# A change to a kernel

A Trainium2 kernel in raw Bass. Each change is traced through the code before it is run; then its result is given, and at the end why.

## The inputs

From the reference program:

~~~python
kernel_name = 'mk_cond_resid_d2_seqx_r8_5cfb20'
~~~

The reference program's inputs, by name, type and shape:

~~~text
x: float32 [32, 32, 256]
itok_B_0_7: int32 [32]
L0_cond_weights: float32 [8, 32, 32]
L1_cond_Wg: float32 [256, 1024]
L1_cond_Wu: float32 [256, 1024]
L1_cond_Wd: float32 [1024, 256]
L1_cond_Ag: float32 [8, 256, 16]
L1_cond_Bg: float32 [8, 16, 1024]
L1_cond_Au: float32 [8, 256, 16]
L1_cond_Bu: float32 [8, 16, 1024]
L1_cond_Ad: float32 [8, 1024, 16]
L1_cond_Bd: float32 [8, 16, 256]
~~~

## The kernel

This version passes the check below.

~~~python
from contextlib import ExitStack
import concourse.bass as bass
from concourse import mybir
F32 = mybir.dt.float32
F32R = mybir.dt.float32r
I32 = mybir.dt.int32
ALU = mybir.AluOpType
ACT = mybir.ActivationFunctionType
AX = mybir.AxisListType
ENG = mybir.EngineType
def cond_resid_kernel(nc, x, idx, w0, Wg, Wu, Wd, A_in, B_all, A_down, out):
    S, C, D = x.shape
    N, R2, BW = B_all.shape
    R = R2 // 2
    I = Wg.shape[1]
    P = 128
    SG = P // C
    G = S // SG
    K = D // P
    CH = 512
    NC = I // CH
    T = CH // P
    KK = NC * T
    Q = G * NC
    LR = SG * R
    WX = 2 * LR + D
    assert 2 * LR == P and SG * C == P and 2 * R == C and BW == 2 * I + D
    with ExitStack() as ctx:
        def sb(name, shape, dt=F32):
            return ctx.enter_context(nc.sbuf_tensor(name, shape, dt))
        def sem(name):
            return ctx.enter_context(nc.semaphore(name))
        def bank(name):
            return ctx.enter_context(nc.psum_tensor(name, [P, 512], F32))
        idx_i = sb("idx_i", [P, S], I32)
        idx_f = sb("idx_f", [P, G, SG])
        own = sb("own", [P, 2 * SG])
        idx_own = sb("idx_own", [P, G])
        n_row = sb("n_row", [P, N])
        act_warm = sb("act_warm", [P, 1])
        onehot = sb("onehot", [P, G, N])
        idx_sel = sb("idx_sel", [P, G, SG])
        ident = sb("ident", [P, P])
        w0_rep = sb("w0_rep", [P, C, N])
        w0_own = sb("w0_own", [P, G, C])
        w0_diag = sb("w0_diag", [P, G, SG, C])
        x_sb = sb("x_sb", [P, G, D])
        x1 = sb("x1", [P, G, K, P])
        xT = sb("xT", [P, G, 4, P])
        xs_hi = sb("xs_hi", [P, 2, 4, P], F32R)
        xs_lo = sb("xs_lo", [P, 2, 4, P], F32R)
        a_raw = sb("a_raw", [P, 2, N, K, R])
        a_grp = sb("a_grp", [P, 2, K, 2, SG, R])
        xa = sb("xa", [P, 2, 2, SG, 2, R])
        w_raw = sb("w_raw", [P, NC, 2, K, CH])
        w_hi = sb("w_hi", [P, 2, K, I], F32R)
        w_lo = sb("w_lo", [P, 2, K, I], F32R)
        row = sb("row", [P, 1], I32)
        row_bit = sb("row_bit", [P, 1], I32)
        is_lo = sb("is_lo", [P, 1])
        sign_lo = sb("sign_lo", [P, 1])
        b_raw = sb("b_raw", [P, 2, 2 * I])
        bd_raw = sb("bd_raw", [P, 2, D])
        b_grp = sb("b_grp", [P, 2, 2 * I], F32R)
        bd_grp = sb("bd_grp", [P, 2, D], F32R)
        ad_raw = sb("ad_raw", [P, N, KK, R])
        ad_hl = sb("ad_hl", [P, N, 2, KK, R], F32R)
        wd_raw = sb("wd_raw", [P, NC, T, D])
        wdx = sb("wdx", [P, 2, KK, WX], F32R)
        sg = sb("sg", [P, 2, CH])
        h = sb("h", [P, 2, T, P])
        hT_hi = sb("hT_hi", [P, 2, T, P], F32R)
        hT_lo = sb("hT_lo", [P, 2, T, P], F32R)
        xd = sb("xd", [P, SG, 2, R])
        xd_hi = sb("xd_hi", [P, P], F32R)
        xd_lo = sb("xd_lo", [P, P], F32R)
        out_sb = sb("out_sb", [P, 2, D])
        w0_prod = sg
        gate_ps = [bank(f"gate_ps{i}") for i in range(2)]
        up_ps = [bank(f"up_ps{i}") for i in range(2)]
        y_ps = [bank(f"y_ps{i}") for i in range(2)]
        hT_ps = bank("hT_ps")
        xdT_ps = bank("xdT_ps")
        l0_ps, x1T_ps, a_ps, xaT_ps = gate_ps, up_ps, y_ps, [hT_ps, xdT_ps]
        idx_in = sem("idx_in")
        w0_in = sem("w0_in")
        x_in = [sem(f"x_in{i}") for i in range(G // 2)]
        a_in = sem("a_in")
        wg_in = [sem(f"wg_in{c}") for c in range(NC)]
        wu_in = [sem(f"wu_in{c}") for c in range(NC)]
        ad_in = sem("ad_in")
        wd_in = sem("wd_in")
        b_raw_in = [sem(f"b_raw_in{i}") for i in range(2)]
        bd_raw_in = [sem(f"bd_raw_in{i}") for i in range(2)]
        b_gate_hi_ready = sem("b_gate_hi_ready")
        b_gate_ready = sem("b_gate_ready")
        b_up_hi_ready = sem("b_up_hi_ready")
        b_up_ready = sem("b_up_ready")
        bd_hi_ready = sem("bd_hi_ready")
        bd_grp_ready = sem("bd_grp_ready")
        row_ready = sem("row_ready")
        consts_ready = sem("consts_ready")
        out_sent = [sem(f"out_sent{i}") for i in range(2)]
        dve_step = sem("dve_step")
        ident_step = sem("ident_step")
        ident_ready = sem("ident_ready")
        n_row_ready = sem("n_row_ready")
        diag_zeroed = sem("diag_zeroed")
        w0_own_ready = sem("w0_own_ready")
        diag_ready = sem("diag_ready")
        l0_done = sem("l0_done")
        x1_ready = sem("x1_ready")
        x1T_done = sem("x1T_done")
        x1T_ready = sem("x1T_ready")
        a_grp_ready = sem("a_grp_ready")
        a_done = sem("a_done")
        xa_ready = sem("xa_ready")
        xaT_done = sem("xaT_done")
        xaT_ready = sem("xaT_ready")
        split_hi = sem("split_hi")
        split_lo = sem("split_lo")
        xs_hi_ready = sem("xs_hi_ready")
        xs_lo_ready = sem("xs_lo_ready")
        ad_grp_ready = sem("ad_grp_ready")
        gate_done = sem("gate_done")
        up_done = sem("up_done")
        silu_ready = sem("silu_ready")
        h_ready = sem("h_ready")
        hT_done = sem("hT_done")
        hT_hi_ready = sem("hT_hi_ready")
        hT_lo_ready = sem("hT_lo_ready")
        down_done = sem("down_done")
        xd_ready = sem("xd_ready")
        xdT_done = sem("xdT_done")
        xd_hi_ready = sem("xd_hi_ready")
        xd_lo_ready = sem("xd_lo_ready")
        y_done = sem("y_done")
        out_ready = sem("out_ready")
        def w_chunk(mat, c, arrived):
            cols = slice(c * CH, (c + 1) * CH)
            return (w_raw[:, c, mat], w_hi[:, mat, :, cols], w_lo[:, mat, :, cols], (arrived, 16))
        WD = slice(LR, LR + D)
        splits = [
            w_chunk(0, 0, wg_in[0]),
            w_chunk(1, 0, wu_in[0]),
            w_chunk(0, 1, wg_in[1]),
            w_chunk(1, 1, wu_in[1]),
            (ad_raw[:], ad_hl[:, :, 0], ad_hl[:, :, 1], (ad_in, 16)),
            (wd_raw[:, 0], wdx[:, 0, 0:T, WD], wdx[:, 1, 0:T, WD], (wd_in, 16)),
            (wd_raw[:, 1], wdx[:, 0, T:KK, WD], wdx[:, 1, T:KK, WD], (wd_in, 16)),
        ]
        W_SPLIT, AD_SPLIT, WD_SPLIT = {(0, 0): 1, (1, 0): 2, (0, 1): 3, (1, 1): 4}, 5, (6, 7)
        SPLIT_AT = {5: [0], 6: [1], 9: [2], 10: [3, 4]}
        STEPS = G + 3
        B_AT, XS_AT = 7, 8
        def by_tile(ap):
            return ap.rearrange("q (p k) -> q k p", k=K)
        def rank_cols(g):
            return slice(0, LR) if g % 2 == 0 else slice(D, D + LR)
        def out_cols(g):
            return slice(LR, LR + D) if g % 2 == 0 else slice(0, D)
        tok = x.rearrange("(g s) c d -> (s c) g d", g=G)
        out_tok = out.rearrange("(g s) c d -> g (s c) d", g=G)
        block = ctx.enter_context(nc.Block())
        def load_x(eng, i):
            eng.dma_start(x_sb[:, 2 * i:2 * i + 2], tok[:, 2 * i:2 * i + 2]).then_inc(x_in[i], 16)
        def load_w(eng, c):
            for m, (W, arrived) in enumerate(((Wg, wg_in), (Wu, wu_in))):
                eng.dma_start(w_raw[:, c, m], W.rearrange("(p k) i -> p k i", k=K)[:, :, c * CH:(c + 1) * CH]
                              ).then_inc(arrived[c], 16)
        @block.sync
        def _(sp):
            sp.dma_start(idx_i[:], idx.partition_broadcast(P)).then_inc(idx_in, 16)
            sp.dma_start(w0_rep[:], w0).then_inc(w0_in, 16)
            for i in range(2, G // 2):
                load_x(sp, i)
            load_w(sp, 0)
            sp.wait_ge(idx_in, 16)
            def gather_b(g):
                _, ns = nc.values_load_multi_w_load_instructions(
                    idx_i[0:1, SG * g:SG * (g + 1)], engines=[ENG.SP], min_val=0, max_val=N - 1,
                    skip_runtime_bounds_check_because="adapter indices are 0..N-1")
                if g >= 2:
                    sp.wait_ge(b_up_ready, g - 1)
                for s in range(SG):
                    rows = B_all[bass.ds(ns[s], 1), :, 0:2 * I].rearrange("a r i -> (a r) i")
                    sp.dma_start(b_raw[s * C:(s + 1) * C, g % 2], rows).then_inc(b_raw_in[g % 2], 16)
                if g == 0:
                    load_w(sp, 1)
                    sp.dma_start(ad_raw[:], A_down).then_inc(ad_in, 16)
                    sp.dma_start(wd_raw[:].rearrange("p c t d -> p c (t d)"),
                                 Wd.rearrange("(c p t) d -> p c (t d)", c=NC, t=T)).then_inc(wd_in, 16)
                if g >= 2:
                    sp.wait_ge(bd_grp_ready, g - 1)
                for s in range(SG):
                    rows = B_all[bass.ds(ns[s], 1), :, 2 * I:BW].rearrange("a r i -> (a r) i")
                    sp.dma_start(bd_raw[s * C:(s + 1) * C, g % 2], rows).then_inc(bd_raw_in[g % 2], 16)
            def store(g):
                sp.wait_ge(out_ready, g + 1)
                sp.dma_start(out_tok[g], out_sb[:, g % 2]).then_inc(out_sent[g % 2], 16)
            gather_b(0)
            gather_b(1)
            for g in range(G):
                if g + 2 < G:
                    gather_b(g + 2)
                if g >= 2:
                    store(g - 2)
            store(G - 2)
            store(G - 1)
            for b in range(2):
                sp.wait_ge(out_sent[b], 16 * (G // 2))
        @block.gpsimd
        def _(pool):
            pool.memset(ident[:], 0.0).then_inc(ident_step, 1)
            pool.wait_ge(ident_step, 1)
            pool.affine_select(out=ident[:], in_=ident[:], compare_op=ALU.not_equal, fill=1.0, base=0,
                               pattern=[[-1, P]], channel_multiplier=1).then_inc(ident_ready, 1)
            pool.memset(w0_diag[:], 0.0).then_inc(diag_zeroed, 1)
            pool.iota(row[:], pattern=[[0, 1]], base=0, channel_multiplier=1).then_inc(row_ready, 1)
            pool.wait_ge(idx_in, 16)
            pool.wait_ge(a_in, 16)
            def adapters(g):
                _, ns = nc.values_load_multi_w_load_instructions(
                    idx_i[0:1, SG * g:SG * (g + 1)], engines=[ENG.Pool], min_val=0, max_val=N - 1,
                    skip_runtime_bounds_check_because="adapter indices are 0..N-1")
                return ns
            for g in range(G):
                ns = adapters(g)
                if g >= 2:
                    pool.wait_ge(a_done, g - 1)
                for s in range(SG):
                    last = pool.tensor_copy(
                        a_grp[:, g % 2, :, :, s, :],
                        a_raw[:, :, bass.ds(ns[s], 1), :, :].rearrange("p m a k r -> p k (m a) r"))
                last.then_inc(a_grp_ready, 1)
            pool.wait_ge(split_hi, AD_SPLIT)
            pool.wait_ge(split_lo, AD_SPLIT)
            for g in range(G):
                ns = adapters(g)
                at = 0 if g % 2 == 0 else LR + D
                if g >= 2:
                    pool.wait_ge(down_done, NC * (g - 1))
                for s in range(SG):
                    last = pool.tensor_copy(
                        wdx[:, :, :, at + s * R:at + (s + 1) * R].rearrange("p l t r -> p (l t) r"),
                        ad_hl[:, bass.ds(ns[s], 1)].rearrange("p a l t r -> p (a l t) r"))
                last.then_inc(ad_grp_ready, 1)
        @block.scalar
        def _(act):
            load_x(act, 0)
            act.dma_start(a_raw[:], A_in).then_inc(a_in, 16)
            load_x(act, 1)
            act.wait_ge(n_row_ready, 1)
            act.activation(act_warm[:], n_row[:, 0:1], ACT.Silu)
            act.wait_ge(diag_zeroed, 1)
            for i in range(G // 2):
                act.wait_ge(w0_own_ready, i + 1)
                gs = slice(2 * i, 2 * i + 2)
                for s in range(SG):
                    rows = slice(s * C, (s + 1) * C)
                    last = act.activation(w0_diag[rows, gs, s, :], w0_own[rows, gs, :], ACT.Copy)
                last.then_inc(diag_ready, 1)
            def x1T_out(g):
                act.wait_ge(x1T_done, g + 1)
                act.activation(xT[:, g, 0:K], x1T_ps[g % 2][:, 0:K * P].rearrange("p (k t) -> p k t", k=K),
                               ACT.Copy).then_inc(x1T_ready, 1)
            def xaT_out(g):
                act.wait_ge(xaT_done, g + 1)
                act.activation(xT[:, g, K:K + 2], xaT_ps[g % 2][:, 0:2 * P].rearrange("p (m t) -> p m t", m=2),
                               ACT.Copy).then_inc(xaT_ready, 1)
            def weight_hi(i):
                raw, hi, _, (arrived, count) = splits[i]
                act.wait_ge(arrived, count)
                act.activation(hi, raw, ACT.Copy).then_inc(split_hi, 1)
            def group_hi(g):
                act.wait_ge(x1T_ready, g + 1)
                act.wait_ge(xaT_ready, g + 1)
                if g >= 2:
                    act.wait_ge(up_done, NC * (g - 1))
                act.activation(xs_hi[:, g % 2], xT[:, g], ACT.Copy).then_inc(xs_hi_ready, 1)
            def b_hi(g, mat):
                act.wait_ge(b_raw_in[g % 2], 16 * SG * (g // 2 + 1))
                if g == 0:
                    act.wait_ge(consts_ready, 2)
                if g >= 2:
                    act.wait_ge((gate_done, up_done)[mat], NC * (g - 1))
                cols = slice(mat * I, (mat + 1) * I)
                act.activation(b_grp[:, g % 2, cols], b_raw[:, g % 2, cols], ACT.Copy, scale=sign_lo[:]
                               ).then_inc((b_gate_hi_ready, b_up_hi_ready)[mat], 1)
            def bd_hi(g):
                act.wait_ge(bd_raw_in[g % 2], 16 * SG * (g // 2 + 1))
                if g >= 2:
                    act.wait_ge(y_done, g - 1)
                act.activation(bd_grp[:, g % 2], bd_raw[:, g % 2], ACT.Copy, scale=sign_lo[:]).then_inc(bd_hi_ready, 1)
            for t in range(STEPS):
                if 1 <= t <= G:
                    x1T_out(t - 1)
                if 3 <= t:
                    xaT_out(t - 3)
                if t == B_AT:
                    b_hi(0, 0)
                    b_hi(0, 1)
                if t == XS_AT:
                    group_hi(0)
                for i in SPLIT_AT.get(t, []):
                    weight_hi(i)
            def silu(q):
                act.wait_ge(gate_done, q + 1)
                if q >= 2:
                    act.wait_ge(h_ready, q - 1)
                act.activation(sg[:, q % 2], gate_ps[q % 2][:], ACT.Silu).then_inc(silu_ready, 1)
            def hidden_hi(q):
                act.wait_ge(hT_done, q + 1)
                if q >= 2:
                    act.wait_ge(down_done, q - 1)
                act.activation(hT_hi[:, q % 2], hT_ps[:].rearrange("p (t n) -> p t n", t=T),
                               ACT.Copy).then_inc(hT_hi_ready, 1)
            def rank_hi(g):
                act.wait_ge(xdT_done, g + 1)
                if g >= 1:
                    act.wait_ge(y_done, g)
                act.activation(xd_hi[:], xdT_ps[:, 0:P], ACT.Copy).then_inc(xd_hi_ready, 1)
            for q in range(Q + 1):
                g, c = q // NC, q % NC
                if q < Q:
                    silu(q)
                if q >= 1:
                    hidden_hi(q - 1)
                if c == 0 and g + 1 < G:
                    group_hi(g + 1)
                if c == 1 and g >= 1:
                    rank_hi(g - 1)
                if q == 0:
                    weight_hi(5)
                if q == 1:
                    weight_hi(6)
                    bd_hi(0)
                if q < Q and g + 1 < G:
                    b_hi(g + 1, c)
                if c == 1 and g + 1 < G:
                    bd_hi(g + 1)
            rank_hi(G - 1)
        @block.tensor
        def _(pe):
            def l0(g):
                if g % 2 == 0:
                    pe.wait_ge(diag_ready, g // 2 + 1)
                    pe.wait_ge(x_in[g // 2], 16)
                if g >= 2:
                    pe.wait_ge(x1_ready, g - 1)
                pe.matmul(l0_ps[g % 2][:, 0:D], w0_diag[:, g].rearrange("p s c -> p (s c)"), x_sb[:, g],
                          start=True, stop=True).then_inc(l0_done, 1)
            def x1_turn(g):
                if g == 0:
                    pe.wait_ge(ident_ready, 1)
                pe.wait_ge(x1_ready, g + 1)
                if g >= 2:
                    pe.wait_ge(x1T_ready, g - 1)
                for k in range(K):
                    mm = pe.transpose(x1T_ps[g % 2][:, k * P:(k + 1) * P], x1[:, g, k], ident[:])
                mm.then_inc(x1T_done, 1)
            def rank_in(g):
                pe.wait_ge(x1T_ready, g + 1)
                pe.wait_ge(a_grp_ready, g + 1)
                if g >= 2:
                    pe.wait_ge(xa_ready, g - 1)
                for k in range(K):
                    mm = pe.matmul(a_ps[g % 2][:, 0:2 * LR], xT[:, g, k],
                                   a_grp[:, g % 2, k].rearrange("p m s r -> p (m s r)"),
                                   start=(k == 0), stop=(k == K - 1))
                mm.then_inc(a_done, 1)
            def xa_turn(g):
                pe.wait_ge(xa_ready, g + 1)
                if g >= 2:
                    pe.wait_ge(xaT_ready, g - 1)
                for m in range(2):
                    mm = pe.transpose(xaT_ps[g % 2][:, m * P:(m + 1) * P],
                                      xa[:, g % 2, m].rearrange("p s l r -> p (s l r)"), ident[:])
                mm.then_inc(xaT_done, 1)
            for t in range(STEPS):
                if t < G:
                    l0(t)
                if 1 <= t <= G:
                    x1_turn(t - 1)
                if 2 <= t <= G + 1:
                    rank_in(t - 2)
                if 3 <= t:
                    xa_turn(t - 3)
            def half_mlp(q, mat, ps, done):
                g, c = q // NC, q % NC
                cols = slice(c * CH, (c + 1) * CH)
                b = g % 2
                if g == 0:
                    pe.wait_ge(split_hi, W_SPLIT[mat, c])
                    pe.wait_ge(split_lo, W_SPLIT[mat, c])
                for k in range(K):
                    pe.matmul(ps, xs_hi[:, b, k], w_hi[:, mat, k, cols], start=(k == 0), stop=False)
                    pe.matmul(ps, xs_hi[:, b, k], w_lo[:, mat, k, cols], start=False, stop=False)
                    pe.matmul(ps, xs_lo[:, b, k], w_hi[:, mat, k, cols], start=False, stop=False)
                if c == 0 and mat == 0:
                    pe.wait_ge(b_gate_ready, g + 1)
                if c == 0 and mat == 1:
                    pe.wait_ge(b_up_ready, g + 1)
                rows = b_grp[:, b, mat * I + c * CH:mat * I + (c + 1) * CH]
                pe.matmul(ps, xs_hi[:, b, K + mat], rows, start=False, stop=False)
                pe.matmul(ps, xs_lo[:, b, K + mat], rows, start=False, stop=True).then_inc(done, 1)
            def gate(q):
                g, c = q // NC, q % NC
                if c == 0:
                    pe.wait_ge(xs_hi_ready, g + 1)
                    pe.wait_ge(xs_lo_ready, g + 1)
                if q >= 2:
                    pe.wait_ge(silu_ready, q - 1)
                half_mlp(q, 0, gate_ps[q % 2][:], gate_done)
            def up(q):
                if q >= 2:
                    pe.wait_ge(h_ready, q - 1)
                half_mlp(q, 1, up_ps[q % 2][:], up_done)
            def hidden_turn(q):
                pe.wait_ge(h_ready, q + 1)
                if q == 0:
                    pe.wait_ge(xaT_ready, G)
                else:
                    pe.wait_ge(hT_hi_ready, q)
                    pe.wait_ge(hT_lo_ready, q)
                for t in range(T):
                    mm = pe.transpose(hT_ps[:, t * P:(t + 1) * P], h[:, q % 2, t], ident[:])
                mm.then_inc(hT_done, 1)
            def down(q):
                g, c = q // NC, q % NC
                if c == 0:
                    pe.wait_ge(ad_grp_ready, g + 1)
                    if g >= 2:
                        pe.wait_ge(out_ready, g - 1)
                if g == 0:
                    pe.wait_ge(split_hi, WD_SPLIT[c])
                    pe.wait_ge(split_lo, WD_SPLIT[c])
                pe.wait_ge(hT_hi_ready, q + 1)
                pe.wait_ge(hT_lo_ready, q + 1)
                at = 0 if g % 2 == 0 else LR
                ps = y_ps[g % 2][:, 0:LR + D]
                for t in range(T):
                    kk = c * T + t
                    hi, lo = (wdx[:, l, kk, at:at + LR + D] for l in range(2))
                    pe.matmul(ps, hT_hi[:, q % 2, t], hi, start=(kk == 0), stop=False)
                    pe.matmul(ps, hT_hi[:, q % 2, t], lo, start=False, stop=False)
                    mm = pe.matmul(ps, hT_lo[:, q % 2, t], hi, start=False, stop=(kk == KK - 1))
                mm.then_inc(down_done, 1)
            def rank_turn(g):
                pe.wait_ge(xd_ready, g + 1)
                if g >= 1:
                    pe.wait_ge(xd_hi_ready, g)
                    pe.wait_ge(xd_lo_ready, g)
                pe.transpose(xdT_ps[:, 0:P], xd[:].rearrange("p s l r -> p (s l r)"), ident[:]).then_inc(xdT_done, 1)
            def rank_out(g):
                pe.wait_ge(bd_grp_ready, g + 1)
                pe.wait_ge(xd_hi_ready, g + 1)
                pe.wait_ge(xd_lo_ready, g + 1)
                ps = y_ps[g % 2][:, out_cols(g)]
                pe.matmul(ps, xd_hi[:], bd_grp[:, g % 2], start=False, stop=False, skip_group_check=True)
                pe.matmul(ps, xd_lo[:], bd_grp[:, g % 2], start=False, stop=True,
                          skip_group_check=True).then_inc(y_done, 1)
            for q in range(Q + 1):
                g, c = q // NC, q % NC
                if q < Q:
                    gate(q)
                if q >= 1:
                    hidden_turn(q - 1)
                if c == 1 and g >= 1:
                    rank_turn(g - 1)
                if q < Q:
                    up(q)
                if c == 1 and g >= 1:
                    rank_out(g - 1)
                if q >= 1:
                    down(q - 1)
            rank_turn(G - 1)
            rank_out(G - 1)
        @block.vector
        def _(dve):
            steps = 0
            def chain(ins):
                nonlocal steps
                steps += 1
                ins.then_inc(dve_step, 1)
                dve.wait_ge(dve_step, steps)
            for n in range(N):
                last = dve.memset(n_row[:, n:n + 1], float(n))
            last.then_inc(n_row_ready, 1)
            chain(dve.memset(own[:], 0.0))
            for s in range(SG):
                last = dve.memset(own[s * C:(s + 1) * C, s:2 * SG:SG], 1.0)
            chain(last)
            dve.wait_ge(idx_in, 16)
            chain(dve.tensor_copy(idx_f[:].rearrange("p g s -> p (g s)"), idx_i[:]))
            own_g = own[:, 0:SG].unsqueeze(1).to_broadcast([P, G, SG])
            chain(dve.tensor_tensor(idx_sel[:], idx_f[:], own_g, ALU.mult))
            chain(dve.tensor_reduce(idx_own[:], idx_sel[:], AX.X, ALU.add))
            chain(dve.tensor_tensor(onehot[:], idx_own[:].unsqueeze(2).to_broadcast([P, G, N]),
                                    n_row[:].unsqueeze(1).to_broadcast([P, G, N]), ALU.is_equal))
            dve.wait_ge(row_ready, 1)
            chain(dve.tensor_scalar(row_bit[:], row[:], R, None, ALU.bitwise_and))
            dve.tensor_scalar(is_lo[:], row_bit[:], 1.0 / R, None, ALU.mult).then_inc(consts_ready, 1)
            dve.tensor_scalar(sign_lo[:], row_bit[:], -2.0 / R, 1.0, ALU.mult, ALU.add).then_inc(consts_ready, 1)
            dve.wait_ge(w0_in, 16)
            def own_weights(i):
                prod = w0_prod[:, i % 2].rearrange("p (g c n) -> p g c n", g=2, c=C)
                if i >= 2:
                    dve.wait_ge(w0_own_ready, i - 1)
                for j in range(2):
                    last = dve.tensor_tensor(
                        prod[:, j], w0_rep[:],
                        onehot[:, 2 * i + j].unsqueeze(1).to_broadcast([P, C, N]), ALU.mult)
                chain(last)
                dve.tensor_reduce(w0_own[:, 2 * i:2 * i + 2], prod, AX.X, ALU.add).then_inc(w0_own_ready, 1)
            def x1_add(g):
                dve.wait_ge(l0_done, g + 1)
                dve.tensor_tensor(x1[:, g], by_tile(l0_ps[g % 2][:, 0:D]), by_tile(x_sb[:, g]),
                                  ALU.add).then_inc(x1_ready, 1)
            def xa_place(g):
                dve.wait_ge(a_done, g + 1)
                if g >= 2:
                    dve.wait_ge(xaT_done, g - 1)
                dve.tensor_tensor(
                    xa[:, g % 2].rearrange("p m s l r -> p (m s) l r"),
                    a_ps[g % 2][:, 0:2 * LR].rearrange("p (j r) -> p j r", r=R).unsqueeze(2)
                    .to_broadcast([P, 2 * SG, 2, R]),
                    own[:].unsqueeze(2).unsqueeze(3).to_broadcast([P, 2 * SG, 2, R]), ALU.mult).then_inc(xa_ready, 1)
            def weight_lo(i):
                raw, hi, lo, _ = splits[i]
                dve.wait_ge(split_hi, i + 1)
                dve.tensor_tensor(lo, raw, hi.bitcast(F32), ALU.subtract).then_inc(split_lo, 1)
            def b_lo(g, mat):
                dve.wait_ge((b_gate_hi_ready, b_up_hi_ready)[mat], g + 1)
                rows = b_grp[:, g % 2, mat * I:(mat + 1) * I]
                dve.scalar_tensor_tensor(out=rows, in0=b_raw[:, g % 2, mat * I:(mat + 1) * I], scalar=is_lo[:],
                                         in1=rows.bitcast(F32), op0=ALU.mult, op1=ALU.add
                                         ).then_inc((b_gate_ready, b_up_ready)[mat], 1)
            def bd_lo(g):
                dve.wait_ge(bd_hi_ready, g + 1)
                dve.scalar_tensor_tensor(out=bd_grp[:, g % 2], in0=bd_raw[:, g % 2], scalar=is_lo[:],
                                         in1=bd_grp[:, g % 2].bitcast(F32), op0=ALU.mult, op1=ALU.add
                                         ).then_inc(bd_grp_ready, 1)
            def group_lo(g):
                dve.wait_ge(xs_hi_ready, g + 1)
                dve.tensor_tensor(xs_lo[:, g % 2], xT[:, g], xs_hi[:, g % 2].bitcast(F32),
                                  ALU.subtract).then_inc(xs_lo_ready, 1)
            own_weights(0)
            own_weights(1)
            for t in range(STEPS):
                if t < G:
                    x1_add(t)
                if t in (0, 2):
                    own_weights(2 + t // 2)
                if 2 <= t <= G + 1:
                    xa_place(t - 2)
                if t == B_AT:
                    b_lo(0, 0)
                    b_lo(0, 1)
                if t == XS_AT:
                    group_lo(0)
                for i in SPLIT_AT.get(t, []):
                    weight_lo(i)
            def hidden_lo(q):
                dve.wait_ge(hT_hi_ready, q + 1)
                dve.tensor_tensor(hT_lo[:, q % 2], hT_ps[:].rearrange("p (t n) -> p t n", t=T),
                                  hT_hi[:, q % 2].bitcast(F32), ALU.subtract).then_inc(hT_lo_ready, 1)
            def hidden(q):
                dve.wait_ge(silu_ready, q + 1)
                dve.wait_ge(up_done, q + 1)
                if q >= 2:
                    dve.wait_ge(hT_done, q - 1)
                dve.tensor_tensor(h[:, q % 2], up_ps[q % 2][:].rearrange("n (p t) -> n t p", t=T),
                                  sg[:, q % 2].rearrange("n (p t) -> n t p", t=T), ALU.mult).then_inc(h_ready, 1)
            def rank_place(g):
                dve.wait_ge(down_done, NC * (g + 1))
                if g >= 1:
                    dve.wait_ge(xdT_done, g)
                dve.tensor_tensor(
                    xd[:], y_ps[g % 2][:, rank_cols(g)].rearrange("p (s r) -> p s r", s=SG).unsqueeze(2)
                    .to_broadcast([P, SG, 2, R]),
                    own[:, 0:SG].unsqueeze(2).unsqueeze(3).to_broadcast([P, SG, 2, R]), ALU.mult).then_inc(xd_ready, 1)
            def rank_lo(g):
                dve.wait_ge(xd_hi_ready, g + 1)
                dve.tensor_tensor(xd_lo[:], xdT_ps[:, 0:P], xd_hi[:].bitcast(F32), ALU.subtract).then_inc(xd_lo_ready, 1)
            def final(g):
                dve.wait_ge(y_done, g + 1)
                if g >= 2:
                    dve.wait_ge(out_sent[g % 2], 16 * (g // 2))
                dve.tensor_tensor(by_tile(out_sb[:, g % 2]), by_tile(y_ps[g % 2][:, out_cols(g)]), x1[:, g],
                                  ALU.add).then_inc(out_ready, 1)
            for q in range(Q + 1):
                g, c = q // NC, q % NC
                if c == 1 and g >= 1:
                    rank_place(g - 1)
                if q >= 1:
                    hidden_lo(q - 1)
                if c == 1 and g >= 1:
                    rank_lo(g - 1)
                if q < Q:
                    hidden(q)
                if c == 1 and g >= 1:
                    final(g - 1)
                if c == 0 and g + 1 < G:
                    group_lo(g + 1)
                if q == 0:
                    weight_lo(5)
                if q == 1:
                    weight_lo(6)
                    bd_lo(0)
                if q < Q and g + 1 < G:
                    b_lo(g + 1, c)
                if c == 1 and g + 1 < G:
                    bd_lo(g + 1)
            rank_place(G - 1)
            rank_lo(G - 1)
            final(G - 1)
def kernel(x, itok_B_0_7, L0_cond_weights, L1_cond_Wg, L1_cond_Wu, L1_cond_Wd, L1_cond_Ag, L1_cond_Bg,
           L1_cond_Au, L1_cond_Bu, L1_cond_Ad, L1_cond_Bd):
    import numpy as _np
    import concourse.bacc as _bacc
    from concourse import mybir as _mybir
    from concourse.bass_utils import run_bass_kernel_spmd as _run
    P, T = 128, 4
    N, D, R = L1_cond_Ag.shape
    I = L1_cond_Ad.shape[1]
    a_in = _np.stack([L1_cond_Ag, L1_cond_Au]).reshape(2, N, P, D // P, R).transpose(2, 0, 1, 3, 4)
    a_down = _np.reshape(L1_cond_Ad, (N, I // (P * T), P, T, R)).transpose(2, 0, 1, 3, 4).reshape(P, N, I // P, R)
    w0 = _np.transpose(L0_cond_weights, (1, 2, 0))
    C = w0.shape[0]
    b_all = _np.concatenate([L1_cond_Bg, L1_cond_Bu, L1_cond_Bd], axis=2)
    data = {
        "x": x, "idx": itok_B_0_7, "w0": _np.concatenate([w0] * (P // C)),
        "Wg": L1_cond_Wg, "Wu": L1_cond_Wu, "Wd": L1_cond_Wd, "A_in": a_in,
        "B_all": _np.concatenate([b_all, b_all], axis=1), "A_down": a_down,
    }
    nc = _bacc.Bacc("TRN2", target_bir_lowering=False, num_devices=1)
    arrays, args = {}, []
    for name, a in data.items():
        a = _np.ascontiguousarray(a)
        arrays[f"in_{name}"] = a
        args.append(nc.dram_tensor(f"in_{name}", a.shape, _mybir.dt.from_np(a.dtype), kind="ExternalInput").ap())
    args.append(nc.dram_tensor("out_dram", x.shape, _mybir.dt.float32, kind="ExternalOutput").ap())
    cond_resid_kernel(nc, *args)
    r = _run(nc, [arrays], core_ids=[0])
    return r.results[0]["out_dram"]
~~~

## The check

Each version is built for the chip and then run in the instruction-level simulator with its race detector on. The run must end, and the outputs must be finite and agree with the reference within bounds. A version can fail by a data race, a semaphore race, a deadlock, NaN or inf, wrong values, a read of memory that it has not written, or a refusal by the build. The simulator fills memory that was never written with NaN and refuses most reads of bytes that still belong to an earlier tile. The race detector takes semaphore waits and drains, with what follows from them, as order. Queue order serves between TensorE's matmuls and transposes, except in the row-tile case below; on another engine it does not order a compute instruction's write after an earlier compute instruction's read, whatever the distance. It also counts as data races, when nothing orders them, two engines on one PSUM bank and 32-partition quadrant, reads included; two matmuls from different row tiles of one tiling mode into one bank and quadrant; and two Pool instructions in which different Q7 cores both read or both write the same 16 partitions, the cores being counted from each operand's start partition. A wait on an engine's compute instruction covers its earlier compute instructions. Most reads of SBUF or PSUM bytes last written under another tensor's name are refused, padding included.

## Change 1, to the kernel above

~~~diff
--- before.py
+++ after.py
@@ -42,6 +42,7 @@
         idx_sel = sb("idx_sel", [P, G, SG])
         ident = sb("ident", [P, P])
         w0_rep = sb("w0_rep", [P, C, N])
+        w0_prod = sb("w0_prod", [P, 2, C, N])
         w0_own = sb("w0_own", [P, G, C])
         w0_diag = sb("w0_diag", [P, G, SG, C])
         x_sb = sb("x_sb", [P, G, D])
@@ -75,13 +76,19 @@
         xd_hi = sb("xd_hi", [P, P], F32R)
         xd_lo = sb("xd_lo", [P, P], F32R)
         out_sb = sb("out_sb", [P, 2, D])
-        w0_prod = sg
         gate_ps = [bank(f"gate_ps{i}") for i in range(2)]
         up_ps = [bank(f"up_ps{i}") for i in range(2)]
         y_ps = [bank(f"y_ps{i}") for i in range(2)]
         hT_ps = bank("hT_ps")
-        xdT_ps = bank("xdT_ps")
-        l0_ps, x1T_ps, a_ps, xaT_ps = gate_ps, up_ps, y_ps, [hT_ps, xdT_ps]
+        side_ps = bank("side_ps")
+        def l0_at(g):
+            return (gate_ps[g] if g < 2 else side_ps)[:, 0:D]
+        def x1T_at(g):
+            return (up_ps[g] if g < 2 else side_ps)[:, D:D + K * P]
+        def a_at(g):
+            return (y_ps[g] if g < 2 else side_ps)[:, 0:2 * LR]
+        def xaT_at(g):
+            return (hT_ps, side_ps)[min(g, 1)][:, D:D + 2 * P]
         idx_in = sem("idx_in")
         w0_in = sem("w0_in")
         x_in = [sem(f"x_in{i}") for i in range(G // 2)]
@@ -89,7 +96,7 @@
         wg_in = [sem(f"wg_in{c}") for c in range(NC)]
         wu_in = [sem(f"wu_in{c}") for c in range(NC)]
         ad_in = sem("ad_in")
-        wd_in = sem("wd_in")
+        wd_in = [sem(f"wd_in{c}") for c in range(NC)]
         b_raw_in = [sem(f"b_raw_in{i}") for i in range(2)]
         bd_raw_in = [sem(f"bd_raw_in{i}") for i in range(2)]
         b_gate_hi_ready = sem("b_gate_hi_ready")
@@ -143,16 +150,13 @@
         splits = [
             w_chunk(0, 0, wg_in[0]),
             w_chunk(1, 0, wu_in[0]),
+            (ad_raw[:], ad_hl[:, :, 0], ad_hl[:, :, 1], (ad_in, 16)),
             w_chunk(0, 1, wg_in[1]),
             w_chunk(1, 1, wu_in[1]),
-            (ad_raw[:], ad_hl[:, :, 0], ad_hl[:, :, 1], (ad_in, 16)),
-            (wd_raw[:, 0], wdx[:, 0, 0:T, WD], wdx[:, 1, 0:T, WD], (wd_in, 16)),
-            (wd_raw[:, 1], wdx[:, 0, T:KK, WD], wdx[:, 1, T:KK, WD], (wd_in, 16)),
+            (wd_raw[:, 0], wdx[:, 0, 0:T, WD], wdx[:, 1, 0:T, WD], (wd_in[0], 16)),
+            (wd_raw[:, 1], wdx[:, 0, T:KK, WD], wdx[:, 1, T:KK, WD], (wd_in[1], 16)),
         ]
-        W_SPLIT, AD_SPLIT, WD_SPLIT = {(0, 0): 1, (1, 0): 2, (0, 1): 3, (1, 1): 4}, 5, (6, 7)
-        SPLIT_AT = {5: [0], 6: [1], 9: [2], 10: [3, 4]}
-        STEPS = G + 3
-        B_AT, XS_AT = 7, 8
+        W_SPLIT, AD_SPLIT, WD_SPLIT = {(0, 0): 1, (1, 0): 2, (0, 1): 4, (1, 1): 5}, 3, (6, 7)
         def by_tile(ap):
             return ap.rearrange("q (p k) -> q k p", k=K)
         def rank_cols(g):
@@ -172,8 +176,6 @@
         def _(sp):
             sp.dma_start(idx_i[:], idx.partition_broadcast(P)).then_inc(idx_in, 16)
             sp.dma_start(w0_rep[:], w0).then_inc(w0_in, 16)
-            for i in range(2, G // 2):
-                load_x(sp, i)
             load_w(sp, 0)
             sp.wait_ge(idx_in, 16)
             def gather_b(g):
@@ -186,10 +188,12 @@
                     rows = B_all[bass.ds(ns[s], 1), :, 0:2 * I].rearrange("a r i -> (a r) i")
                     sp.dma_start(b_raw[s * C:(s + 1) * C, g % 2], rows).then_inc(b_raw_in[g % 2], 16)
                 if g == 0:
+                    sp.dma_start(ad_raw[:], A_down).then_inc(ad_in, 16)
+                    load_x(sp, 1)
                     load_w(sp, 1)
-                    sp.dma_start(ad_raw[:], A_down).then_inc(ad_in, 16)
-                    sp.dma_start(wd_raw[:].rearrange("p c t d -> p c (t d)"),
-                                 Wd.rearrange("(c p t) d -> p c (t d)", c=NC, t=T)).then_inc(wd_in, 16)
+                    for c in range(NC):
+                        sp.dma_start(wd_raw[:, c].rearrange("p t d -> p (t d)"),
+                                     Wd.rearrange("(c p t) d -> c p (t d)", c=NC, t=T)[c]).then_inc(wd_in[c], 16)
                 if g >= 2:
                     sp.wait_ge(bd_grp_ready, g - 1)
                 for s in range(SG):
@@ -200,6 +204,8 @@
                 sp.dma_start(out_tok[g], out_sb[:, g % 2]).then_inc(out_sent[g % 2], 16)
             gather_b(0)
             gather_b(1)
+            for i in range(2, G // 2):
+                load_x(sp, i)
             for g in range(G):
                 if g + 2 < G:
                     gather_b(g + 2)
@@ -224,7 +230,7 @@
                     idx_i[0:1, SG * g:SG * (g + 1)], engines=[ENG.Pool], min_val=0, max_val=N - 1,
                     skip_runtime_bounds_check_because="adapter indices are 0..N-1")
                 return ns
-            for g in range(G):
+            def gather_a(g):
                 ns = adapters(g)
                 if g >= 2:
                     pool.wait_ge(a_done, g - 1)
@@ -233,11 +239,12 @@
                         a_grp[:, g % 2, :, :, s, :],
                         a_raw[:, :, bass.ds(ns[s], 1), :, :].rearrange("p m a k r -> p k (m a) r"))
                 last.then_inc(a_grp_ready, 1)
-            pool.wait_ge(split_hi, AD_SPLIT)
-            pool.wait_ge(split_lo, AD_SPLIT)
-            for g in range(G):
+            def gather_ad(g):
                 ns = adapters(g)
                 at = 0 if g % 2 == 0 else LR + D
+                if g == 0:
+                    pool.wait_ge(split_hi, AD_SPLIT)
+                    pool.wait_ge(split_lo, AD_SPLIT)
                 if g >= 2:
                     pool.wait_ge(down_done, NC * (g - 1))
                 for s in range(SG):
@@ -245,15 +252,22 @@
                         wdx[:, :, :, at + s * R:at + (s + 1) * R].rearrange("p l t r -> p (l t) r"),
                         ad_hl[:, bass.ds(ns[s], 1)].rearrange("p a l t r -> p (a l t) r"))
                 last.then_inc(ad_grp_ready, 1)
+            gather_a(0)
+            gather_a(1)
+            gather_a(2)
+            for g in range(G):
+                gather_ad(g)
+                if g + 3 < G:
+                    gather_a(g + 3)
         @block.scalar
         def _(act):
             load_x(act, 0)
             act.dma_start(a_raw[:], A_in).then_inc(a_in, 16)
-            load_x(act, 1)
             act.wait_ge(n_row_ready, 1)
             act.activation(act_warm[:], n_row[:, 0:1], ACT.Silu)
-            act.wait_ge(diag_zeroed, 1)
-            for i in range(G // 2):
+            def diagonal(i):
+                if i == 0:
+                    act.wait_ge(diag_zeroed, 1)
                 act.wait_ge(w0_own_ready, i + 1)
                 gs = slice(2 * i, 2 * i + 2)
                 for s in range(SG):
@@ -262,11 +276,11 @@
                 last.then_inc(diag_ready, 1)
             def x1T_out(g):
                 act.wait_ge(x1T_done, g + 1)
-                act.activation(xT[:, g, 0:K], x1T_ps[g % 2][:, 0:K * P].rearrange("p (k t) -> p k t", k=K),
+                act.activation(xT[:, g, 0:K], x1T_at(g).rearrange("p (k t) -> p k t", k=K),
                                ACT.Copy).then_inc(x1T_ready, 1)
             def xaT_out(g):
                 act.wait_ge(xaT_done, g + 1)
-                act.activation(xT[:, g, K:K + 2], xaT_ps[g % 2][:, 0:2 * P].rearrange("p (m t) -> p m t", m=2),
+                act.activation(xT[:, g, K:K + 2], xaT_at(g).rearrange("p (m t) -> p m t", m=2),
                                ACT.Copy).then_inc(xaT_ready, 1)
             def weight_hi(i):
                 raw, hi, _, (arrived, count) = splits[i]
@@ -292,18 +306,19 @@
                 if g >= 2:
                     act.wait_ge(y_done, g - 1)
                 act.activation(bd_grp[:, g % 2], bd_raw[:, g % 2], ACT.Copy, scale=sign_lo[:]).then_inc(bd_hi_ready, 1)
-            for t in range(STEPS):
-                if 1 <= t <= G:
-                    x1T_out(t - 1)
-                if 3 <= t:
-                    xaT_out(t - 3)
-                if t == B_AT:
-                    b_hi(0, 0)
-                    b_hi(0, 1)
-                if t == XS_AT:
-                    group_hi(0)
-                for i in SPLIT_AT.get(t, []):
-                    weight_hi(i)
+            diagonal(0)
+            weight_hi(0)
+            x1T_out(0)
+            x1T_out(1)
+            diagonal(1)
+            weight_hi(1)
+            xaT_out(0)
+            xaT_out(1)
+            group_hi(0)
+            for mat in range(2):
+                b_hi(0, mat)
+            for i in (2, 3, 4):
+                weight_hi(i)
             def silu(q):
                 act.wait_ge(gate_done, q + 1)
                 if q >= 2:
@@ -317,9 +332,11 @@
                                ACT.Copy).then_inc(hT_hi_ready, 1)
             def rank_hi(g):
                 act.wait_ge(xdT_done, g + 1)
+                if g + 3 < G:
+                    act.wait_ge(xaT_done, g + 4)
                 if g >= 1:
                     act.wait_ge(y_done, g)
-                act.activation(xd_hi[:], xdT_ps[:, 0:P], ACT.Copy).then_inc(xd_hi_ready, 1)
+                act.activation(xd_hi[:], side_ps[:, 0:P], ACT.Copy).then_inc(xd_hi_ready, 1)
             for q in range(Q + 1):
                 g, c = q // NC, q % NC
                 if q < Q:
@@ -330,15 +347,20 @@
                     group_hi(g + 1)
                 if c == 1 and g >= 1:
                     rank_hi(g - 1)
-                if q == 0:
-                    weight_hi(5)
+                if c == 1 and g + 2 < G:
+                    xaT_out(g + 2)
+                if q in (0, 1):
+                    weight_hi(5 + q)
                 if q == 1:
-                    weight_hi(6)
                     bd_hi(0)
                 if q < Q and g + 1 < G:
                     b_hi(g + 1, c)
                 if c == 1 and g + 1 < G:
                     bd_hi(g + 1)
+                if c == 0 and g + 2 < G:
+                    x1T_out(g + 2)
+                if c == 1 and g in (1, 3):
+                    diagonal((g + 3) // 2)
             rank_hi(G - 1)
         @block.tensor
         def _(pe):
@@ -347,45 +369,35 @@
                     pe.wait_ge(diag_ready, g // 2 + 1)
                     pe.wait_ge(x_in[g // 2], 16)
                 if g >= 2:
-                    pe.wait_ge(x1_ready, g - 1)
-                pe.matmul(l0_ps[g % 2][:, 0:D], w0_diag[:, g].rearrange("p s c -> p (s c)"), x_sb[:, g],
+                    pe.wait_ge(xaT_ready, g)
+                if g >= 4:
+                    pe.wait_ge(xd_lo_ready, g - 3)
+                pe.matmul(l0_at(g), w0_diag[:, g].rearrange("p s c -> p (s c)"), x_sb[:, g],
                           start=True, stop=True).then_inc(l0_done, 1)
             def x1_turn(g):
                 if g == 0:
                     pe.wait_ge(ident_ready, 1)
                 pe.wait_ge(x1_ready, g + 1)
-                if g >= 2:
-                    pe.wait_ge(x1T_ready, g - 1)
                 for k in range(K):
-                    mm = pe.transpose(x1T_ps[g % 2][:, k * P:(k + 1) * P], x1[:, g, k], ident[:])
+                    mm = pe.transpose(x1T_at(g)[:, k * P:(k + 1) * P], x1[:, g, k], ident[:])
                 mm.then_inc(x1T_done, 1)
             def rank_in(g):
                 pe.wait_ge(x1T_ready, g + 1)
                 pe.wait_ge(a_grp_ready, g + 1)
-                if g >= 2:
-                    pe.wait_ge(xa_ready, g - 1)
                 for k in range(K):
-                    mm = pe.matmul(a_ps[g % 2][:, 0:2 * LR], xT[:, g, k],
+                    mm = pe.matmul(a_at(g), xT[:, g, k],
                                    a_grp[:, g % 2, k].rearrange("p m s r -> p (m s r)"),
                                    start=(k == 0), stop=(k == K - 1))
                 mm.then_inc(a_done, 1)
             def xa_turn(g):
                 pe.wait_ge(xa_ready, g + 1)
-                if g >= 2:
-                    pe.wait_ge(xaT_ready, g - 1)
                 for m in range(2):
-                    mm = pe.transpose(xaT_ps[g % 2][:, m * P:(m + 1) * P],
+                    mm = pe.transpose(xaT_at(g)[:, m * P:(m + 1) * P],
                                       xa[:, g % 2, m].rearrange("p s l r -> p (s l r)"), ident[:])
                 mm.then_inc(xaT_done, 1)
-            for t in range(STEPS):
-                if t < G:
-                    l0(t)
-                if 1 <= t <= G:
-                    x1_turn(t - 1)
-                if 2 <= t <= G + 1:
-                    rank_in(t - 2)
-                if 3 <= t:
-                    xa_turn(t - 3)
+            for stage in (l0, x1_turn, rank_in, xa_turn):
+                for g in range(2):
+                    stage(g)
             def half_mlp(q, mat, ps, done):
                 g, c = q // NC, q % NC
                 cols = slice(c * CH, (c + 1) * CH)
@@ -419,7 +431,7 @@
             def hidden_turn(q):
                 pe.wait_ge(h_ready, q + 1)
                 if q == 0:
-                    pe.wait_ge(xaT_ready, G)
+                    pe.wait_ge(xaT_ready, 1)
                 else:
                     pe.wait_ge(hT_hi_ready, q)
                     pe.wait_ge(hT_lo_ready, q)
@@ -449,9 +461,10 @@
             def rank_turn(g):
                 pe.wait_ge(xd_ready, g + 1)
                 if g >= 1:
-                    pe.wait_ge(xd_hi_ready, g)
                     pe.wait_ge(xd_lo_ready, g)
-                pe.transpose(xdT_ps[:, 0:P], xd[:].rearrange("p s l r -> p (s l r)"), ident[:]).then_inc(xdT_done, 1)
+                if g + 3 < G:
+                    pe.wait_ge(xa_ready, g + 4)
+                pe.transpose(side_ps[:, 0:P], xd[:].rearrange("p s l r -> p (s l r)"), ident[:]).then_inc(xdT_done, 1)
             def rank_out(g):
                 pe.wait_ge(bd_grp_ready, g + 1)
                 pe.wait_ge(xd_hi_ready, g + 1)
@@ -462,18 +475,27 @@
                           skip_group_check=True).then_inc(y_done, 1)
             for q in range(Q + 1):
                 g, c = q // NC, q % NC
+                n = g + 2
                 if q < Q:
                     gate(q)
                 if q >= 1:
                     hidden_turn(q - 1)
+                if c == 0 and n < G:
+                    l0(n)
                 if c == 1 and g >= 1:
                     rank_turn(g - 1)
+                if c == 1 and n < G:
+                    xa_turn(n)
                 if q < Q:
                     up(q)
+                if c == 0 and n < G:
+                    x1_turn(n)
                 if c == 1 and g >= 1:
                     rank_out(g - 1)
                 if q >= 1:
                     down(q - 1)
+                if c == 0 and n < G:
+                    rank_in(n)
             rank_turn(G - 1)
             rank_out(G - 1)
         @block.vector
@@ -504,18 +526,17 @@
             dve.tensor_scalar(sign_lo[:], row_bit[:], -2.0 / R, 1.0, ALU.mult, ALU.add).then_inc(consts_ready, 1)
             dve.wait_ge(w0_in, 16)
             def own_weights(i):
-                prod = w0_prod[:, i % 2].rearrange("p (g c n) -> p g c n", g=2, c=C)
-                if i >= 2:
-                    dve.wait_ge(w0_own_ready, i - 1)
+                if i >= 1:
+                    dve.wait_ge(w0_own_ready, i)
                 for j in range(2):
                     last = dve.tensor_tensor(
-                        prod[:, j], w0_rep[:],
+                        w0_prod[:, j], w0_rep[:],
                         onehot[:, 2 * i + j].unsqueeze(1).to_broadcast([P, C, N]), ALU.mult)
                 chain(last)
-                dve.tensor_reduce(w0_own[:, 2 * i:2 * i + 2], prod, AX.X, ALU.add).then_inc(w0_own_ready, 1)
+                dve.tensor_reduce(w0_own[:, 2 * i:2 * i + 2], w0_prod[:], AX.X, ALU.add).then_inc(w0_own_ready, 1)
             def x1_add(g):
                 dve.wait_ge(l0_done, g + 1)
-                dve.tensor_tensor(x1[:, g], by_tile(l0_ps[g % 2][:, 0:D]), by_tile(x_sb[:, g]),
+                dve.tensor_tensor(x1[:, g], by_tile(l0_at(g)), by_tile(x_sb[:, g]),
                                   ALU.add).then_inc(x1_ready, 1)
             def xa_place(g):
                 dve.wait_ge(a_done, g + 1)
@@ -523,7 +544,7 @@
                     dve.wait_ge(xaT_done, g - 1)
                 dve.tensor_tensor(
                     xa[:, g % 2].rearrange("p m s l r -> p (m s) l r"),
-                    a_ps[g % 2][:, 0:2 * LR].rearrange("p (j r) -> p j r", r=R).unsqueeze(2)
+                    a_at(g).rearrange("p (j r) -> p j r", r=R).unsqueeze(2)
                     .to_broadcast([P, 2 * SG, 2, R]),
                     own[:].unsqueeze(2).unsqueeze(3).to_broadcast([P, 2 * SG, 2, R]), ALU.mult).then_inc(xa_ready, 1)
             def weight_lo(i):
@@ -546,21 +567,18 @@
                 dve.tensor_tensor(xs_lo[:, g % 2], xT[:, g], xs_hi[:, g % 2].bitcast(F32),
                                   ALU.subtract).then_inc(xs_lo_ready, 1)
             own_weights(0)
+            x1_add(0)
+            x1_add(1)
             own_weights(1)
-            for t in range(STEPS):
-                if t < G:
-                    x1_add(t)
-                if t in (0, 2):
-                    own_weights(2 + t // 2)
-                if 2 <= t <= G + 1:
-                    xa_place(t - 2)
-                if t == B_AT:
-                    b_lo(0, 0)
-                    b_lo(0, 1)
-                if t == XS_AT:
-                    group_lo(0)
-                for i in SPLIT_AT.get(t, []):
-                    weight_lo(i)
+            weight_lo(0)
+            xa_place(0)
+            xa_place(1)
+            weight_lo(1)
+            group_lo(0)
+            for mat in range(2):
+                b_lo(0, mat)
+            for i in (2, 3, 4):
+                weight_lo(i)
             def hidden_lo(q):
                 dve.wait_ge(hT_hi_ready, q + 1)
                 dve.tensor_tensor(hT_lo[:, q % 2], hT_ps[:].rearrange("p (t n) -> p t n", t=T),
@@ -582,7 +600,7 @@
                     own[:, 0:SG].unsqueeze(2).unsqueeze(3).to_broadcast([P, SG, 2, R]), ALU.mult).then_inc(xd_ready, 1)
             def rank_lo(g):
                 dve.wait_ge(xd_hi_ready, g + 1)
-                dve.tensor_tensor(xd_lo[:], xdT_ps[:, 0:P], xd_hi[:].bitcast(F32), ALU.subtract).then_inc(xd_lo_ready, 1)
+                dve.tensor_tensor(xd_lo[:], side_ps[:, 0:P], xd_hi[:].bitcast(F32), ALU.subtract).then_inc(xd_lo_ready, 1)
             def final(g):
                 dve.wait_ge(y_done, g + 1)
                 if g >= 2:
@@ -591,27 +609,33 @@
                                   ALU.add).then_inc(out_ready, 1)
             for q in range(Q + 1):
                 g, c = q // NC, q % NC
+                n = g + 2
                 if c == 1 and g >= 1:
                     rank_place(g - 1)
+                if c == 0 and n < G:
+                    x1_add(n)
                 if q >= 1:
                     hidden_lo(q - 1)
                 if c == 1 and g >= 1:
                     rank_lo(g - 1)
                 if q < Q:
                     hidden(q)
+                if c == 1 and g in (1, 3):
+                    own_weights((g + 3) // 2)
                 if c == 1 and g >= 1:
                     final(g - 1)
                 if c == 0 and g + 1 < G:
                     group_lo(g + 1)
-                if q == 0:
-                    weight_lo(5)
+                if q in (0, 1):
+                    weight_lo(5 + q)
                 if q == 1:
-                    weight_lo(6)
                     bd_lo(0)
                 if q < Q and g + 1 < G:
                     b_lo(g + 1, c)
                 if c == 1 and g + 1 < G:
                     bd_lo(g + 1)
+                if c == 0 and n < G:
+                    xa_place(n)
             rank_place(G - 1)
             rank_lo(G - 1)
             final(G - 1)
~~~

### Trace

1. The hunks in order.
- `w0_prod` becomes its own SBUF tensor `[P, 2, C, N]` instead of an alias of `sg`.
- `xdT_ps` becomes `side_ps`. The helpers `l0_at`, `x1T_at`, `a_at` and `xaT_at` use separate banks for early groups and `side_ps` afterwards.
- `wd_in` becomes one semaphore per chunk. The adapter split moves to third place, with new split constants.
- SP: `load_x` 1 goes into `gather_b(0)`, 2 and up go after `gather_b(1)`, and the Wd load is cut in two.
- Pool: `gather_a` and `gather_ad` are interleaved.
- ACT: a prologue for groups 0 and 1. `x1T_out`, `xaT_out` and `diagonal` for later groups move into the q loop. `rank_hi` gains an `xaT_done` wait.
- PE: new waits in `l0` and `rank_turn`, with front-end stages interleaved into the q loop.
- DVE: the same interleaving of `x1_add`, `xa_place` and `own_weights`.

2. Shapes. `xT` holds 4 slabs and K + 2 are written, so K = 2 and D = 256. With 2*LR = 128, LR = 64. The inputs and `2 * R == C` give R = 16, C = 32, SG = 4. `diagonal((g + 3) // 2)` for g in (1, 3) gives 2 and 3, so G = 8. NC = 2, I = 1024, Q = 16. The old product view of 512 columns as (2, 32, N) gives N = 8. In `side_ps`, l0 takes columns 0:256, x1T 256:512, a 0:128, xaT 256:512 and xdT 0:128. All fit 512 columns. PSUM still has eight banks: 2 + 2 + 2 + 1 + 1.

3. SBUF space, in bytes per partition. Index, constant and identity tensors: 1268. `w0_rep`, `w0_prod`, `w0_own`, `w0_diag`: 8192. `x_sb`, `x1`, `xT`: 32768. `xs_*`: 8192. `a_raw`, `a_grp`, `xa`: 6144. `w_raw`, `w_hi`, `w_lo`: 49152. The B buffers: 36864. `ad_*`, `wd_raw`, `wdx`: 45056. `sg`, `h`, `hT_*`: 16384. `xd*` and `out_sb`: 3584. The sum is 207604, below about 208 KiB. Padding on a few tiny tensors does not consume about 5,200 bytes. Space closes.

4. Split order. The list is now w(0,0), w(1,0), ad, w(0,1), w(1,1), wd0, wd1. The counts 1, 2, 3, 4, 5, 6, 7 match `W_SPLIT`, `AD_SPLIT` and `WD_SPLIT`. ACT and DVE both walk 0, 1, 2, 3, 4, then 5 and 6 at q = 0 and 1. Each `wd_in[c]` receives one 16. This closes.

5. Prologue banks. `l0(0)` and `l0(1)` use the gate banks, x1T the up banks, a the y banks, `xaT(0)` `hT_ps`, and `xaT(1)` `side_ps`. `x1_turn` waits `x1_ready`, `rank_in` waits `x1T_ready` and `xa_turn` waits `xa_ready`, so the gate, up and y banks are read out before the MLP reuses them. `hidden_turn(0)` waits `xaT_ready` at 1, which is `xaT_out(0)`, the only reader of `hT_ps` before it. This closes.

6. Is `l0(n)` ordered behind every old user of `side_ps`? At q = 0, `l0(2)` waits `xaT_ready` 2, hence `xaT_out(1)`. At q = 4, `l0(4)` waits `xaT_ready` 4 and `xd_lo_ready` 1, covering `xa_turn(3)` and `rank_turn(0)`. At q = 10, `l0(7)` waits 7 and 4, matching `xa_turn(6)` and `rank_turn(3)`. Then `x1_turn(n)` waits for `x1_add(n)`, and `rank_in(n)` for `x1T_out(n)`. `rank_turn(0)` at q = 3 waits `xa_ready` 4, hence `xa_place(3)`. PE writes therefore follow the reads. At the tail, `rank_turn(5)` at q = 13 has no such wait, but `hidden_turn(12)` waits `h_ready` 13, which follows `silu(12)`, which on ACT follows `xaT_out(7)` of q = 11. This closes.

7. The odd trips put two results in `side_ps` at once: xdT in 0:128 and xaT in 256:512. Does `rank_hi` run beside PE's `xa_turn`? At q = 3, `rank_hi(0)` has `act.wait_ge(xaT_done, g + 4)`, that is 4, so `xa_turn(3)` has ended. That closes for PE against ACT.

8. Are the two readers ordered against each other? At q = 3, ACT issues `rank_hi(0)`, with `.then_inc(xd_hi_ready, 1)`, and then `xaT_out(3)`, whose only wait is `act.wait_ge(xaT_done, g + 1)`, that is 4. The wait in `rank_hi(0)` has already met that value, so ACT goes straight on and reads `side_ps` columns 256:512 on all 128 partitions.

DVE at q = 3 runs `rank_place(0)`, `hidden_lo(2)`, then `rank_lo(0)`. It waits `xd_hi_ready` 1 and reads `side_ps[:, 0:P]` on all 128 partitions.

Does anything put `xaT_out(3)` before `rank_lo(0)`? `xd_hi_ready` is raised by `rank_hi(0)`, which stands in front of `xaT_out(3)`, so it says nothing of the latter. Only `group_hi` and `l0` consume `xaT_ready`, at q = 4. Does anything put `rank_lo(0)` first? `xd_lo_ready` is waited on by PE in `rank_out(0)`, `rank_turn(1)` and `l0(4)`, never by ACT before `xaT_out(3)`. Neither direction is ordered.

The columns are disjoint, but the Trainium skill's PSUM page counts collisions by bank and quadrant, and lists a ScalarE read with a VectorE read among the measured ones. The check counts reads too. This is an unordered pair on one bank, released at almost the same moment by `rank_hi(0)`.

9. Does it recur, and can q = 1 meet it? At q = 1, g = 0, so there is no rank work and `xaT_out(2)` is alone. At q = 5, `rank_lo(1)` meets `xaT_out(4)`, and so on to q = 11 with `rank_lo(4)` and `xaT_out(7)`. The first case is q = 3.

10. Could a deadlock come before q = 3? Pool: `gather_a(2)` waits `a_done` 1 from the prologue. `gather_ad(0)` waits splits 3 and `gather_a(3)` waits `a_done` 2. `rank_in(3)` at q = 2 has its gather. ACT's `x1T_out(2)` at the end of q = 0 waits for `x1_turn(2)`, which follows `up(0)`, fed by `b_lo(0, 1)` and split 2 from the prologue. `xa_place(3)` at q = 2 needs `xaT_done` 2 and `a_done` 4, both reachable. `rank_turn(0)` needs `rank_place(0)`, which needs `down_done` 2, from `down(1)` at q = 2. `diagonal(2)` at q = 3 precedes `l0(4)` at q = 4. No cycle.

11. `own_weights(i)` reuses one buffer; `dve.wait_ge(w0_own_ready, i)` orders the previous reduce before the overwrite. `w0_prod` is written before it is read under its own name. `wdx` rank columns and `a_grp` keep their `down_done` and `a_done` waits. These close.

12. Weighing. Space, splits, prologue banks, PE reuse and progress hold. The fault is `xaT_out(3)` on ACT against `rank_lo(0)` on DVE, both in `side_ps` with no order on any schedule, and it recurs for later groups. Values would be intact without the collision rule, so the forecast is the race detector reporting a PSUM bank conflict.

Verdict before the run: it fails with a data race (chance of passing: 4 in 100).

### Result

The version failed with a data race.

~~~text
PsumBankConflict: PSUM bank conflict (core 0): DVE READ(side_ps) and the earlier Activation READ(side_ps) both use PSUM bank 7, partitions 0-31, and nothing orders them: the earlier instruction is Activation instruction #44 and engine DVE is only synchronized with Activation instructions through #43.
Prior Instruction I-1197 : ACT Activation wait:S[xaT_done]>=4 out=[dt.float32@xT_set+1792:[[4096, 128], [1, 256]]] in=[dt.float32@side_ps_set+256:[[512, 128], [1, 256]], 0, 1, 0] func=ActivationFunctionType.Copy  update:S[xaT_ready]++1
Current Instruction I-2361 : DVE TensorTensor wait:S[xd_hi_ready]>=1 out=[dt.float32r@xd_lo_set:[[128, 128], [1, 128]]] in=[dt.float32@side_ps_set:[[512, 128], [1, 128]], dt.float32@xd_hi_set:[[128, 128], [1, 128]]] op=AluOpType.subtract  update:S[xd_lo_ready]++1
~~~

## Trying a fix

Step 8 found this: the message's Activation READ (`xaT_done`>=4) is `xaT_out(3)`, its DVE READ (`xd_hi_ready`>=1) `rank_lo(0)`, both in bank 7. Step 9's later pairs need order too. A wait on `xd_lo_ready` in `xaT_out` supplies it for groups 3 to 7.

~~~diff
--- before.py
+++ after.py
@@ -281,4 +281,6 @@
             def xaT_out(g):
                 act.wait_ge(xaT_done, g + 1)
+                if g >= 3:
+                    act.wait_ge(xd_lo_ready, g - 2)
                 act.activation(xT[:, g, K:K + 2], xaT_at(g).rearrange("p (m t) -> p m t", m=2),
                                ACT.Copy).then_inc(xaT_ready, 1)
~~~

Groups 3 to 7 now wait for counts 1 to 5, each raised by the `rank_lo` of the same trip. That `rank_lo` needs only `rank_hi` and `hidden_hi`, both ahead of the new wait on ACT, so no cycle arises. The other `side_ps` users are ordered by the waits in `l0`, `x1_turn`, `rank_in` and `rank_turn`. What remains is a second fault hidden behind the first, which a recount of the buffers did not show. Chance of passing: 90 in 100.

The patched version passed the check.

The pass confirms that the new wait orders each pair and brings no deadlock in the simulator; the patched version was not run on a chip. It is a cure. It gives up starting `xaT_out` before `rank_lo` has ended, and holds the later ACT work too. Calling `xaT_out(g + 2)` ahead of `rank_hi(g - 1)` is another place, untested. "needs only `rank_hi` and `hidden_hi`" is too narrow: `rank_place` also waits for `down_done`. The list of waits that order the other `side_ps` users is too short as well: `xa_turn` waits for `xa_ready`, and `rank_hi` waits for `xaT_done`, which orders its read after the write of `xa_turn`.

## Why change 1 failed

The check requires order between two engines on one PSUM bank and quadrant, reads included, and the Trainium skill's page "PSUM — Partial Sum Buffer" guards by bank × quadrant in the same way. Before the change xaT and xdT shared `xdT_ps` too, but all xaT work came earlier: `hidden_turn(0)` waited for `xaT_ready` at G.

On a chip. It would be at risk as well (not run): the page measured ScalarE-read with VectorE-read raising `PSUM_COLLISION` and returning wrong data, when the accesses overlap in time.

The trace in hindsight. Step 8 decided it, naming the pair, the columns and the missing edge. Its sentence that only `group_hi` and `l0` consume `xaT_ready` is too wide, since `hidden_turn(0)` waits for it at 1; it holds for the value 4 that `xaT_out(3)` raises. Step 6 does not list every reuse, but its printed claims hold: `rank_turn(5)` does follow `xaT_out(7)`.

The wait values 4 and 1, the offsets 0 and 256, and the SBUF sum of 207604 recount correctly. The recurrence in step 9, `rank_lo` 1 to 4 at q = 5 to 11, follows from the code, while the message shows only the first pair. The pass of the patched version settles the doubts on deadlock, space and the other `side_ps` reuse for the simulator. Step 2 inferred R, C, SG, G and N from the inputs and index arithmetic; the message's row of 4096 for `xT` agrees with G = 8.

To carry over. When separate PSUM tensors are merged into one bank, list every reader as well as every writer, and check that readers on different engines that share a 32-partition quadrant of it are ordered even at disjoint columns; a wait on one ACT instruction does not cover the next.
